# Time-mix phase: building the residual sum directly in the output tensor, with the matching bookkeeping in the heads phase

A Trainium2 kernel in raw Bass, reviewed for correctness before it was run.

## The reference

~~~python
import numpy as np
import jax
import jax.numpy as jnp
def _softmax(x, axis=-1):
    return jax.nn.softmax(x, axis=axis)
def _gelu(x):
    return jax.nn.gelu(x, approximate=True)
def _silu(x):
    return jax.nn.silu(x)
def _sigmoid(x):
    return jax.nn.sigmoid(x)
def _layernorm(x, axis=-1, eps=1e-05):
    m = jnp.mean(x, axis=axis, keepdims=True)
    v = jnp.var(x, axis=axis, keepdims=True)
    return (x - m) / jnp.sqrt(v + eps)
def _scatter_add(tgt, idx, src, axis=0):
    return tgt.at[idx].add(src)
def _segment_sum(src, seg, n):
    return jax.ops.segment_sum(src, seg, n)
kernel_name = 'mk_prb_d1_jaxref_r4_c1c510'
def setup_inputs(seed: int=0):
    np.random.seed(seed)
    _w = jnp.asarray
    def _L0_attn_setup():
        import jax, jax.numpy as jnp
        import numpy as np
        EPS = 1e-12
        def _ln(x, g, b):
            m = x.mean(-1, keepdims=True)
            v = x.var(-1, keepdims=True)
            return (x - m) / jnp.sqrt(v + EPS) * g + b
        def _shift(x):
            return jnp.pad(x[:, :-1], ((0, 0), (1, 0), (0, 0)))
        key = jax.random.key(seed)
        ks = jax.random.split(key, 20)
        B, T, H = (4, 512, 512)
        I = 4 * H
        f32 = jnp.float32
        def gamma(k):
            return 1.0 + 0.1 * jax.random.normal(k, (H,), f32)
        def beta(k):
            return 0.1 * jax.random.normal(k, (H,), f32)
        def w(k, i, o):
            return 0.02 * jax.random.normal(k, (i, o), f32)
        return {'x': jax.random.normal(ks[0], (B, T, H), f32), 'ln1_g': gamma(ks[1]), 'ln1_b': beta(ks[2]), 'ln2_g': gamma(ks[3]), 'ln2_b': beta(ks[4]), 'tm_g': gamma(ks[5]), 'tm_b': beta(ks[6]), 'time_decay': -(0.2 + jax.random.uniform(ks[7], (H,), f32)), 'time_first': jax.random.uniform(ks[8], (H,), f32), 'Wk': w(ks[9], H, H), 'Wv': w(ks[10], H, H), 'Wr': w(ks[11], H, H), 'Wo': w(ks[12], H, H), 'bo': jnp.zeros((H,), f32), 'cm_g': gamma(ks[13]), 'cm_b': beta(ks[14]), 'Wck': w(ks[15], H, I), 'Wcv': w(ks[16], I, H), 'Wcr': w(ks[17], H, H)}
    _L0_attn_in = _L0_attn_setup()
    def _L0_ffn_setup():
        import jax, jax.numpy as jnp
        import numpy as np
        B, S, HID = (2, 512, 512)
        NUM_HEADS = 16
        HEAD_DIM = HID // NUM_HEADS
        NUM_EXPERTS = 8
        TOP_K = 2
        INTER = 1024
        EPS = 1e-05
        def _rmsnorm(x, w, eps=EPS):
            return x * jax.lax.rsqrt(jnp.mean(x * x, axis=-1, keepdims=True) + eps) * w
        def _moe(x_flat, Wr, Wg, Wu, Wd):
            T = x_flat.shape[0]
            logits = x_flat @ Wr.T
            top_logits, top_idx = jax.lax.top_k(logits, TOP_K)
            probs = jax.nn.softmax(top_logits, axis=-1)
            cw = jnp.zeros((T, NUM_EXPERTS), x_flat.dtype)
            cw = cw.at[jnp.arange(T)[:, None], top_idx].add(probs)
            hg = jnp.einsum('eih,th->eti', Wg, x_flat)
            hu = jnp.einsum('eih,th->eti', Wu, x_flat)
            y = jnp.einsum('ehi,eti->eth', Wd, jax.nn.silu(hg) * hu)
            return jnp.einsum('eth,te->th', y, cw)
        key = jax.random.key(seed)
        ks = jax.random.split(key, 12)
        sd_h = 1.0 / np.sqrt(HID)
        sd_i = 1.0 / np.sqrt(INTER)
        return {'x': jax.random.normal(ks[0], (B, S, HID), jnp.float32), 'Wq': jax.random.normal(ks[1], (HID, HID), jnp.float32) * sd_h, 'Wk': jax.random.normal(ks[2], (HID, HID), jnp.float32) * sd_h, 'Wv': jax.random.normal(ks[3], (HID, HID), jnp.float32) * sd_h, 'Wo': jax.random.normal(ks[4], (HID, HID), jnp.float32) * sd_h, 'w_ln1': jnp.ones((HID,), jnp.float32), 'w_ln2': jnp.ones((HID,), jnp.float32), 'Wr': jax.random.normal(ks[5], (NUM_EXPERTS, HID), jnp.float32) * sd_h, 'Wg': jax.random.normal(ks[6], (NUM_EXPERTS, INTER, HID), jnp.float32) * sd_h, 'Wu': jax.random.normal(ks[7], (NUM_EXPERTS, INTER, HID), jnp.float32) * sd_h, 'Wd': jax.random.normal(ks[8], (NUM_EXPERTS, HID, INTER), jnp.float32) * sd_i}
    _L0_ffn_in = _L0_ffn_setup()
    _d = {'L0_attn_x': _L0_attn_in['x'], 'L0_attn_ln1_g': _L0_attn_in['ln1_g'], 'L0_attn_ln1_b': _L0_attn_in['ln1_b'], 'L0_attn_ln2_g': _L0_attn_in['ln2_g'], 'L0_attn_ln2_b': _L0_attn_in['ln2_b'], 'L0_attn_tm_g': _L0_attn_in['tm_g'], 'L0_attn_tm_b': _L0_attn_in['tm_b'], 'L0_attn_time_decay': _L0_attn_in['time_decay'], 'L0_attn_time_first': _L0_attn_in['time_first'], 'L0_attn_Wk': _L0_attn_in['Wk'], 'L0_attn_Wv': _L0_attn_in['Wv'], 'L0_attn_Wr': _L0_attn_in['Wr'], 'L0_attn_Wo': _L0_attn_in['Wo'], 'L0_attn_bo': _L0_attn_in['bo'], 'L0_attn_cm_g': _L0_attn_in['cm_g'], 'L0_attn_cm_b': _L0_attn_in['cm_b'], 'L0_attn_Wck': _L0_attn_in['Wck'], 'L0_attn_Wcv': _L0_attn_in['Wcv'], 'L0_attn_Wcr': _L0_attn_in['Wcr'], 'L0_ffn_Wq': _L0_ffn_in['Wq'], 'L0_ffn_Wk': _L0_ffn_in['Wk'], 'L0_ffn_Wv': _L0_ffn_in['Wv'], 'L0_ffn_Wo': _L0_ffn_in['Wo'], 'L0_ffn_w_ln1': _L0_ffn_in['w_ln1'], 'L0_ffn_w_ln2': _L0_ffn_in['w_ln2'], 'L0_ffn_Wr': _L0_ffn_in['Wr'], 'L0_ffn_Wg': _L0_ffn_in['Wg'], 'L0_ffn_Wu': _L0_ffn_in['Wu'], 'L0_ffn_Wd': _L0_ffn_in['Wd']}
    _x0 = _d['L0_attn_x']
    _d['L0_attn_x'] = jax.random.normal(jax.random.fold_in(jax.random.key(seed), 1), (4, 512, 512), dtype=_x0.dtype)
    del _x0
    return _d
def reference(L0_attn_x, L0_attn_ln1_g, L0_attn_ln1_b, L0_attn_ln2_g, L0_attn_ln2_b, L0_attn_tm_g, L0_attn_tm_b, L0_attn_time_decay, L0_attn_time_first, L0_attn_Wk, L0_attn_Wv, L0_attn_Wr, L0_attn_Wo, L0_attn_bo, L0_attn_cm_g, L0_attn_cm_b, L0_attn_Wck, L0_attn_Wcv, L0_attn_Wcr, L0_ffn_Wq, L0_ffn_Wk, L0_ffn_Wv, L0_ffn_Wo, L0_ffn_w_ln1, L0_ffn_w_ln2, L0_ffn_Wr, L0_ffn_Wg, L0_ffn_Wu, L0_ffn_Wd):
    def _L0_attn_ref(x, ln1_g, ln1_b, ln2_g, ln2_b, tm_g, tm_b, time_decay, time_first, Wk, Wv, Wr, Wo, bo, cm_g, cm_b, Wck, Wcv, Wcr):
        import jax, jax.numpy as jnp
        import numpy as np
        EPS = 1e-12
        def _ln(x, g, b):
            m = x.mean(-1, keepdims=True)
            v = x.var(-1, keepdims=True)
            return (x - m) / jnp.sqrt(v + EPS) * g + b
        def _shift(x):
            return jnp.pad(x[:, :-1], ((0, 0), (1, 0), (0, 0)))
        B, T, H = x.shape
        x1 = _ln(x, ln1_g, ln1_b)
        xln = _ln(x1, tm_g, tm_b)
        xs = _shift(xln)
        mix = xln * time_first + xs * (1.0 - time_first)
        v = xln @ Wv
        r = jax.nn.sigmoid(mix @ Wr)
        dec = jnp.exp(time_decay[None, :] * (T - 1 - jnp.arange(T))[:, None])
        vmix = jnp.einsum('bth,th->bh', v, dec)[:, None, :]
        time_out = r * (vmix @ Wo + bo)
        x2 = x + time_out
        xc = _ln(_ln(x2, ln2_g, ln2_b), cm_g, cm_b)
        xcs = _shift(xc)
        kc = jnp.square(jax.nn.relu(xcs @ Wck))
        vc = kc @ Wcv
        rc = jax.nn.sigmoid(xc @ Wcr)
        return x2 + rc * vc
    def _L0_ffn_ref(x, Wq, Wk, Wv, Wo, w_ln1, w_ln2, Wr, Wg, Wu, Wd):
        import jax, jax.numpy as jnp
        import numpy as np
        B, S, HID = (2, 512, 512)
        NUM_HEADS = 16
        HEAD_DIM = HID // NUM_HEADS
        NUM_EXPERTS = 8
        TOP_K = 2
        INTER = 1024
        EPS = 1e-05
        def _rmsnorm(x, w, eps=EPS):
            return x * jax.lax.rsqrt(jnp.mean(x * x, axis=-1, keepdims=True) + eps) * w
        def _moe(x_flat, Wr, Wg, Wu, Wd):
            T = x_flat.shape[0]
            logits = x_flat @ Wr.T
            top_logits, top_idx = jax.lax.top_k(logits, TOP_K)
            probs = jax.nn.softmax(top_logits, axis=-1)
            cw = jnp.zeros((T, NUM_EXPERTS), x_flat.dtype)
            cw = cw.at[jnp.arange(T)[:, None], top_idx].add(probs)
            hg = jnp.einsum('eih,th->eti', Wg, x_flat)
            hu = jnp.einsum('eih,th->eti', Wu, x_flat)
            y = jnp.einsum('ehi,eti->eth', Wd, jax.nn.silu(hg) * hu)
            return jnp.einsum('eth,te->th', y, cw)
        b, s, hid = x.shape
        residual = x
        xn = _rmsnorm(x, w_ln1)
        q = (xn @ Wq.T).reshape(b, s, NUM_HEADS, HEAD_DIM)
        k = (xn @ Wk.T).reshape(b, s, NUM_HEADS, HEAD_DIM)
        v = (xn @ Wv.T).reshape(b, s, NUM_HEADS, HEAD_DIM)
        scale = 1.0 / np.sqrt(HEAD_DIM)
        attn = jnp.einsum('bqhd,bkhd->bhqk', q, k) * scale
        causal = jnp.tril(jnp.ones((s, s), bool))
        attn = jnp.where(causal[None, None], attn, -jnp.inf)
        attn = jax.nn.softmax(attn, axis=-1)
        h = jnp.einsum('bhqk,bkhd->bqhd', attn, v).reshape(b, s, hid)
        x = residual + h @ Wo.T
        residual = x
        xn = _rmsnorm(x, w_ln2)
        moe_out = _moe(xn.reshape(-1, hid), Wr, Wg, Wu, Wd).reshape(b, s, hid)
        return residual + moe_out
    x = L0_attn_x
    xn = _layernorm(x, axis=-1)
    x = x + _L0_attn_ref(xn, L0_attn_ln1_g, L0_attn_ln1_b, L0_attn_ln2_g, L0_attn_ln2_b, L0_attn_tm_g, L0_attn_tm_b, L0_attn_time_decay, L0_attn_time_first, L0_attn_Wk, L0_attn_Wv, L0_attn_Wr, L0_attn_Wo, L0_attn_bo, L0_attn_cm_g, L0_attn_cm_b, L0_attn_Wck, L0_attn_Wcv, L0_attn_Wcr) + _L0_ffn_ref(xn, L0_ffn_Wq, L0_ffn_Wk, L0_ffn_Wv, L0_ffn_Wo, L0_ffn_w_ln1, L0_ffn_w_ln2, L0_ffn_Wr, L0_ffn_Wg, L0_ffn_Wu, L0_ffn_Wd)
    return x
_drawn_inputs = setup_inputs
def setup_inputs(seed=0):
    import zlib
    import numpy as np
    out = dict(_drawn_inputs(seed))
    spreads = {'L0_attn_bo': (0.0, 0.494), 'L0_ffn_w_ln1': (1.0, 0.6), 'L0_ffn_w_ln2': (1.0, 0.6)}
    factors = {'L0_attn_ln1_g': 8.0,
     'L0_attn_ln1_b': 6.775,
     'L0_attn_ln2_g': 8.0,
     'L0_attn_ln2_b': 8.0,
     'L0_attn_tm_g': 8.0,
     'L0_attn_tm_b': 5.715,
     'L0_attn_time_decay': 4.97,
     'L0_attn_time_first': 8.0,
     'L0_attn_Wr': 6.826,
     'L0_attn_cm_g': 8.0,
     'L0_attn_cm_b': 8.0,
     'L0_attn_Wcr': 6.846}
    for name, (base, spread) in spreads.items():
        noise = np.random.default_rng([zlib.crc32(name.encode()), seed]).standard_normal(out[name].shape)
        drawn = base * np.exp(spread * noise) if base else spread * noise
        out[name] = jnp.asarray(drawn.astype(out[name].dtype))
    for name, factor in factors.items():
        out[name] = (out[name] * factor).astype(out[name].dtype)
    return out
~~~

## The kernel before

This version passed the check below.

Parts that the change does not touch are left out, as marked.

~~~python
from contextlib import ExitStack
import concourse.bass as bass
from concourse import mybir
F32 = mybir.dt.float32
F32R = mybir.dt.float32r
BF16 = mybir.dt.bfloat16
ALU = mybir.AluOpType
ACT = mybir.ActivationFunctionType
AX = mybir.AxisListType
P = 128
B, S, H = 4, 512, 512
TT = S // P
HC = H // P
HEADS, HD = 16, 32
E = 8
I_CM = 2048
I_MOE = 1024
CH = 256
CK = CH // P
CHUNKS_E = I_MOE // CH
T_ALL = B * TT
TILE = 256
TP = TILE // P
UNITS = (2 * B * S - E) // P + E
WIDES = 16
NARROWS = UNITS - TP * WIDES
TILES = WIDES + NARROWS
TURN_SUBS = 2 * TP + 1
MAX_UNITS = B * S // P
ROUTE = 2 * TT * E + 2 * TT
TOKENS = B * S
SUBS = (NARROWS + 1) * TURN_SUBS
I32 = mybir.dt.int32
NEG = -1.0e30
LN_EPS = 1e-5
LN12_EPS = 1e-12
RMS_EPS = 1e-5
QK_SCALE = HD ** -0.5
# ... lines 39 to 44 left out
def time_mix_phase(nc, psum, ident, d):
    MOMENTS, AFFINE = 2 * TT + 2, 2 * TT
    STATS_A = 3 * MOMENTS + AFFINE
    STATS_C = 2 * MOMENTS + AFFINE
    signals = []
    with ExitStack() as ctx:
        def sb(name, shape, dt=F32):
            return ctx.enter_context(nc.sbuf_tensor("tm_" + name, shape, dt))
        def sem(name):
            signals.append(nc.alloc_semaphore(name="tm_" + name))
            return signals[-1]
        with ExitStack() as shared:
            w_stage = shared.enter_context(nc.sbuf_tensor("tm_w_stage", [P, 3, HC * H], F32))
# ... lines 58 to 71 left out
        x_in = sb("x_in", [P, TT, H])
        xn = sb("xn", [P, TT, H])
        t1 = sb("t1", [P, TT, H])
        xT = sb("xT", [P, HC, S + 2])
# ... lines 76 to 79 left out
        m_lo = sb("m_lo", [P, HC, S], F32R)
        x2 = sb("x2", [P, TT, H])
        xc_hi = sb("xc_hi", [P, HC, S], F32R)
        xc_lo = sb("xc_lo", [P, HC, S], F32R)
        vmix = sb("vmix", [P, HC])
        A, C = 0, 1
# ... lines 86 to 110 left out
        v_done = sem("v_done")
        vmix_step = sem("vmix_step")
        r_done = sem("r_done")
        r_ready = sem("r_ready")
        res_loaded = sem("res_loaded")
        x2_step = sem("x2_step")
        xc_hi_ready = sem("xc_hi_ready")
        xc_lo_ready = sem("xc_lo_ready")
        rc_done = sem("rc_done")
        rc_ready = sem("rc_ready")
        xn_out = sem("xn_out")
        x2_out = sem("x2_out")
        xc_out = sem("xc_out")
        rc_out = sem("rc_out")
        N_CONST = 6
        CONSTS = HC + 2
        R = TT + 1
        tokens = "(j p) h -> p j h"
        block = ctx.enter_context(nc.Block())
        @block.sync
        def _(sp):
            def load_x(b):
                sp.dma_start(x_in[:, :, :], d["x"][b].rearrange(tokens, p=P)).then_inc(x_loaded, 16)
            def xn_rows_out(b):
                sp.wait_ge(xn_ready, b * TT + TT)
                sp.dma_start(d["xn"][b].rearrange(tokens, p=P), xn[:, :, :]).then_inc(xn_out, 16)
            def xc_halves_out(b):
                sp.wait_ge(xc_hi_ready, b * HC + HC)
                sp.dma_start(d["xc_hi"][b], xc_hi[:, :, :].bitcast(F32)).then_inc(xc_out, 16)
                sp.wait_ge(xc_lo_ready, b * HC + HC)
                sp.dma_start(d["xc_lo"][b], xc_lo[:, :, :].bitcast(F32)).then_inc(xc_out, 16)
            def sequence(b, before, more, more2):
                sp.wait_ge(xn_out, b * 16 + 16)
                sp.dma_start(xn_res[:, :, :], d["xn"][b].rearrange(tokens, p=P)).then_inc(res_loaded, 16)
                if more:
                    xn_rows_out(b + 1)
                if more2:
                    load_x(b + 2)
                sp.wait_ge(x2_step, b * 2 * TT + 2 * TT)
                sp.dma_start(d["x2"][b].rearrange(tokens, p=P), x2[:, :, :]).then_inc(x2_out, 16)
                if before:
                    xc_halves_out(b - 1)
            load_x(0)
            sp.dma_start(vecs[:, :, :], d["vecs"]).then_inc(const_in, 16)
            for n in range(4):
                sp.dma_start(rows[:, n, :], d["rows"][n:n + 1, :].partition_broadcast(P)).then_inc(const_in, 16)
            sp.dma_start(bo_row[:, :], d["rows"][4:5, :]).then_inc(const_in, 16)
            for n in range(3):
                sp.dma_start(w_stage[:, n, :], d["w_tm"][n]).then_inc(w_in, 16)
            sp.dma_start(wo[:, :, :], d["w_tm"][3].rearrange("p (k n) -> p k n", k=HC)).then_inc(res_loaded, 16)
            xn_rows_out(0)
            load_x(1)
            sp.wait_ge(res_loaded, 16)
            sp.wait_ge(consts_ready, CONSTS)
            sp.wait_ge(w_lo_ready, 3)
            sequence(0, False, True, True)
            with sp.Fori(1, B - 2) as b:
                sequence(b, True, True, True)
            sequence(B - 2, True, True, False)
            sequence(B - 1, True, False, False)
            xc_halves_out(B - 1)
            sp.wait_ge(w_in, 16 * 3)
            sp.wait_ge(xn_out, 16 * B)
            sp.wait_ge(x2_out, 16 * B)
            sp.wait_ge(xc_out, 32 * (B + 1))
            sp.wait_ge(rc_out, 16 * (B + TT))
        @block.gpsimd
        def _(pool):
            pool.iota(steps_left[:, :], [[-1, S]], base=S - 1, channel_multiplier=0,
                      allow_small_or_imprecise_dtypes=True).then_inc(steps_ready, 1)
            pool.memset(minus_half[:, :], -0.5).then_inc(steps_ready, 1)
            pool.wait_ge(steps_ready, 2)
            def inverse_root(chain, at):
                pool.wait_ge(stat[chain], at + 2 * TT + 1)
                pool.tensor_tensor(rstd[:, chain, :], var_eps[:, chain, :], minus_half[:, :],
                                   ALU.pow).then_inc(rstd_ready[chain], 1)
            def low(dst, src, hi, hi_ready, first, step, ready):
                for c in range(HC):
                    pool.wait_ge(hi_ready, first + step * (c + 1))
                    pool.tensor_tensor(dst[:, c, :], src(c), hi[:, c, :].bitcast(F32), ALU.subtract).then_inc(ready, 1)
            def low_x(b):
                low(x_lo, lambda c: xT[:, c, 1:S + 1], x_hi, x_split, b * 2 * HC, 2, x_lo_ready)
            def low_mix(b):
                low(m_lo, lambda c: mix[:, c, :], m_hi, m_hi_ready, b * HC, 1, m_lo_ready)
            def low_xc(b, xcT):
                low(xc_lo, lambda c: xcT[:, c, :], xc_hi, xc_hi_ready, b * HC, 1, xc_lo_ready)
            def sequence(b, before, more):
                if before:
                    inverse_root(C, (b - 1) * STATS_C)
                if more:
                    inverse_root(A, (b + 1) * STATS_A)
                if before:
                    inverse_root(C, (b - 1) * STATS_C + MOMENTS + AFFINE)
                if more:
                    inverse_root(A, (b + 1) * STATS_A + MOMENTS)
                    inverse_root(A, (b + 1) * STATS_A + 2 * MOMENTS + AFFINE)
                if before:
                    low_xc(b - 1, xcT)
                if more:
                    low_x(b + 1)
                    low_mix(b + 1)
            inverse_root(A, 0)
            inverse_root(A, MOMENTS)
            inverse_root(A, 2 * MOMENTS + AFFINE)
            low_x(0)
            low_mix(0)
            sequence(0, False, True)
            with pool.Fori(1, B - 1) as b:
                sequence(b, True, True)
            sequence(B - 1, True, False)
            inverse_root(C, (B - 1) * STATS_C)
            inverse_root(C, (B - 1) * STATS_C + MOMENTS + AFFINE)
            low_xc(B - 1, mix)
        @block.scalar
        def _(act):
            def normed(dst, src, chain, at, ready):
                act.wait_ge(stat[chain], at + MOMENTS)
                for j in range(TT):
                    act.activation(dst[:, j, :], src[:, j, :], ACT.Identity, bias=nmr[:, chain, j:j + 1],
                                   scale=rstd[:, chain, j:j + 1]).then_inc(ready, 1)
            def norm_x(b):
                normed(xn, x_in, A, b * STATS_A, xn_ready)
            def norm_x1(b):
                normed(t1, t1, A, b * STATS_A + 2 * MOMENTS + AFFINE, norm_ready[A])
            def norm_x2(b):
                normed(t2, t2, C, b * STATS_C + MOMENTS + AFFINE, norm_ready[C])
# ... lines 237 to 255 left out
            def gate_r(b, before):
                if before:
                    act.wait_ge(x2_out, b * 16)
                for j in range(TT):
                    act.wait_ge(r_done, b * R + j + 1)
                    act.activation(x2[:, j, :], psum[HC + j][:, :], ACT.Sigmoid).then_inc(r_ready, 1)
            def gate_rc(b, rc, last=False):
                for j in range(TT):
                    act.wait_ge(rc_done, b * TT + j + 1)
                    act.activation(rc[:, j, :], psum[HC + j][:, :], ACT.Sigmoid).then_inc(rc_ready, 1)
                    if last:
                        act.wait_ge(rc_ready, b * TT + TT + j + 1)
                        act.dma_start(d["rc"][b][j * P:(j + 1) * P, :], rc[:, j, :]).then_inc(rc_out, 16)
                if not last:
                    act.wait_ge(rc_ready, b * TT + 2 * TT)
                    act.dma_start(d["rc"][b].rearrange(tokens, p=P), rc[:, :, :]).then_inc(rc_out, 16)
            def sequence(b, before, more):
                if more:
# ... lines 274 to 306 left out
        def _(dve):
# ... lines 308 to 335 left out
            def norm_xn(b):
                at = b * STATS_A + MOMENTS
                dve.wait_ge(xn_ready, b * TT + TT)
                moments(A, xn, at, LN12_EPS)
                scales(A, at, b * 3 + 1)
                affine_norm(A, t1, xn, R_G1, R_B1, at + MOMENTS)
                moments(A, t1, at + MOMENTS + AFFINE, LN12_EPS)
                scales(A, at + MOMENTS + AFFINE, b * 3 + 2)
            def first_moments_x2(b):
                moments(C, x2, b * STATS_C, LN12_EPS)
            def norm_x2(b):
                at = b * STATS_C
# ... lines 348 to 370 left out
            def residual(b):
                dve.wait_ge(r_done, b * R + R)
                for j in range(TT):
                    dve.wait_ge(r_ready, b * TT + j + 1)
                    dve.tensor_tensor(x2[:, j, :], x2[:, j, :], psum[0][:, :], ALU.mult).then_inc(x2_step, 1)
                dve.wait_ge(res_loaded, b * 16 + 32)
                for j in range(TT):
                    dve.wait_ge(x2_step, b * 2 * TT + j + 1)
                    dve.tensor_tensor(x2[:, j, :], x2[:, j, :], xn_res[:, j, :], ALU.add).then_inc(x2_step, 1)
                dve.wait_ge(x2_step, b * 2 * TT + 2 * TT)
            def sequence(b, before, more, more2):
                if more:
# ... lines 383 to 427 left out
        def _(pe):
# ... lines 429 to 460 left out
            def time_row(b):
# ... lines 462 to 464 left out
                pe.matmul(psum[0][:, :], lhsT=ones_row[:, :], rhs=bo_row[:, :], start=False,
                          stop=True).then_inc(r_done, 1)
            def rc(b):
                pe.wait_ge(xc_lo_ready, b * HC + HC)
                by_token(2, xc_hi, xc_lo, rc_done)
            def sequence(b, before, more):
# ... lines 471 to 478 left out
                if more:
                    pe.wait_ge(x2_step, b * 2 * TT + TT)
                    turn_x(b + 1)
                if before:
# ... lines 483 to 499 left out
class Router:
    MEMBER, SLOTS, DONE = 1, 38 + E, 50 + E
    MASKS, CONSTS = 5, 10
    def __init__(self, nc, ctx, routing):
        def sb(nm, shape, dt=F32):
            return ctx.enter_context(nc.sbuf_tensor("rt_" + nm, shape, dt))
# ... lines 506 to 553 left out
    def use(self, ctx, rank_bank, total_bank, raw):
        def sem(nm):
            return ctx.enter_context(self.nc.semaphore("rt_" + nm))
# ... lines 557 to 705 left out
def heads_phase(nc, psum, ident, causal, routing, first_tile, route, d):
    N = B * HEADS
    LAG = 5
    SLOTS = 8
    SET = 4
    PAIRS = HEADS // 2
    PAIR = 2 * HD
    V_SLOTS = 3
    O_SLOTS = 6
    RAW = 6
    STACK = 3 * HD
    DEEP = 4
    CHUNKS = I_CM // (DEEP * P)
    STEPS = N + LAG + 2
    FIRST_PROJ = HEADS + LAG + 1
    V_HI_COLS, V_HI_STEP, V_HI_TILE = 7 * HD, 4 * HD, 3 * HD
    V_LO_COLS, V_LO_STEP, V_LO_TILE = 3 * HD, 2 * HD, HD
    S_PARTS = (((3, 0),), ((2, 0), (0, 3 * P)), ((1, 0),))
    T_PARTS = (((0, 0),), ((3, 0), (1, P)), ((2, 0),))
    T_COLS = (512, 512, 256)
    T_AT = {0: 0, 3: S, 1: S + P, 2: 2 * S}
    PT_COLS = sum(T_COLS)
# ... lines 728 to 740 left out
    def step_of(k):
# ... lines 742 to 744 left out
        return STEPS
    order, fresh, slices = [], [], []
    def lay_out():
        placed = 0
        for m in range(DEEP):
            slices.append(("up", 0, 0, m))
        for n in range(B * CHUNKS):
            b, c = divmod(n, CHUNKS)
            downs = [("down", b, c, m) for m in range(DEEP)]
            block = []
            for m in range(DEEP):
                block.append(("up", b, c, m))
                here = len(order) + len(block)
                if m < DEEP - 1 and placed < B and step_of(here) >= HEADS * placed + FIRST_PROJ:
                    cut = m + 1
                    for i in range(cut):
                        mine = [("proj", placed, 0, q) for q in range(DEEP) if q * cut // DEEP == i]
                        fresh.append([len(slices) + q for q in range(len(mine))])
                        slices.extend(mine)
                    for i in range(DEEP):
                        block.append(("proj", placed, 0, i))
                        fresh.append([])
                    rest = DEEP - cut
# ... lines 768 to 776 left out
            for m in range(DEEP):
                block.append(downs[m])
                if n + 1 < B * CHUNKS:
                    fresh.append([len(slices)])
                    slices.append(("up", *divmod(n + 1, CHUNKS), m))
                else:
                    fresh.append([])
            order.extend(block)
        assert placed == B and len(fresh) == len(order) == B * 2 * DEEP * CHUNKS + B * TT
    lay_out()
    PIECES = len(order)
    ups_before = [sum(o[0] == "up" for o in order[:k]) for k in range(PIECES + 1)]
    sums_before = [k - ups_before[k] for k in range(PIECES + 1)]
    adds_before = [B + sum(o[0] == "proj" or o[0] == "down" and o[2] == CHUNKS - 1 for o in order[:k])
                   for k in range(PIECES + 1)]
    slice_at = {w: n for n, w in enumerate(slices)}
    proj_at = [order.index(("proj", b, 0, 0)) for b in range(B)]
    assert proj_at[B - 1] == pieces_before(STEPS)
    square_at, scale_at, turn_at, logits_at = {}, {}, {}, {}
    choose_at, odds_at, weigh_at = {}, {}, {}
    for b in range(B):
        k0 = proj_at[b]
        slow = 2 if b < B - 1 else 1
        for j in range(TT):
            square_at[k0 + 1 + j] = b, j
            scale_at[k0 + 2 + slow * j] = b, j
# ... lines 803 to 809 left out
    TAIL = proj_at[B - 1]
# ... lines 811 to 814 left out
    with ExitStack() as ctx:
        def sb(name, shape, dt=F32):
            return ctx.enter_context(nc.sbuf_tensor("hd_" + name, shape, dt))
        def sem(name):
            return ctx.enter_context(nc.semaphore("hd_" + name))
# ... lines 820 to 824 left out
        with ExitStack() as same:
            p_full, o, relu, a = (same.enter_context(nc.sbuf_tensor("hd_" + n, shape, F32)) for n, shape in (
# ... lines 827 to 902 left out
        xn_in = sem("xn_in")
        sq_ready = sem("sq_ready")
        mean_ready = sem("mean_ready")
        rstd_ready = sem("rstd_ready")
        norm_ready = sem("norm_ready")
        rows_out = [sem(f"rows_out{n}") for n in range(2)]
        rows_turned = sem("rows_turned")
        xT_ready = sem("xT_ready")
        logits_done = sem("logits_done")
        logits_taken = sem("logits_taken")
        routed = sem("routed")
        odds_ready = sem("odds_ready")
        x_out = sem("x_out")
        added = sem("added")
        table_filled = sem("table_filled")
        table_in = sem("table_in")
        sent = sem("sent")
        first_in = sem("first_in")
        first_rows = sem("first_rows")
        CONSTS = 6
        S_BANK, T_BANK = psum[0:2], psum[2:4]
        o_bank, misc_bank = psum[4], psum[7]
        def up_bank(k):
            return psum[4] if k >= TAIL and ups_before[k] % 2 else psum[5]
        def sum_bank(k):
            return psum[0] if k >= TAIL and sums_before[k] % 2 else psum[6]
        tokens = "(j p) h -> p j h"
        x_cols = slice(2, S + 2)
        def pieces(s):
# ... lines 932 to 934 left out
        def _(sp):
            def load_slice(w):
                kind, b, c, m = slices[w]
                src = {"up": d["w_up"][c * DEEP + m], "down": d["w_dn"][c * DEEP + m],
                       "proj": d["w_o"][m]}[kind]
                sp.dma_start(raw[:, w % RAW, :], src).then_inc(raw_in[w % RAW], 16)
            def load_slot(g):
# ... lines 942 to 950 left out
            def load_xn(b):
                sp.dma_start(xp[:, :, :], d["xn"][b].rearrange(tokens, p=P)).then_inc(xn_in, 16)
            def load_gate(b, j):
                n = b * TT + j
                sp.dma_start(gate[:, n % 2, :], d["rc"][b, j * P:(j + 1) * P, :]).then_inc(gate_in[n % 2], 16)
            load_slice(0)
            load_slot(0)
# ... lines 958 to 965 left out
                sp.wait_ge(w_lo_ready, w + 1)
                load_slice(w + RAW)
                load_slot(w + 2)
            sp.dma_start(vecs[:, :, :], d["vecs"]).then_inc(const_in, 16)
            sp.dma_start(wr[:, :, :], d["w_r"]).then_inc(const_in, 16)
            for g in range(DEEP + 2, SLOTS):
                load_slot(g)
            load_v(0)
            load_v(1)
            load_xn(0)
            for j in range(2):
                load_gate(0, j)
            for b in range(B):
                sp.dma_start(d["out"][b * S:(b + 1) * S, :].rearrange("(p r) h -> p (r h)", p=P),
                             d["x"][b].rearrange("(p r) h -> p (r h)", p=P)).then_inc(x_out, 16)
            def follow(k):
                for w in fresh[k]:
                    if w + RAW < len(slices):
                        sp.wait_ge(w_lo_ready, w + 1)
                        load_slice(w + RAW)
                kind, b, c, m = order[k]
                if kind == "up" and c == CHUNKS - 1 and m == DEEP - 1 and b + 1 < B:
                    sp.wait_ge(up_done, ups_before[k] + 1)
                    load_mix(b + 1)
                if kind == "down" and c == CHUNKS - 1 and b * TT + m + 2 < B * TT:
                    sp.wait_ge(gated, b * TT + m + 1)
                    load_gate(*divmod(b * TT + m + 2, TT))
            for s in range(STEPS):
# ... lines 994 to 1001 left out
                if s % HEADS == 0 and 2 * HEADS <= s:
                    b = s // HEADS - 1
                    sp.wait_ge(norm_ready, b * TT)
                    sp.wait_ge(added, 16 * adds_before[proj_at[b - 1] + TT])
                    load_xn(b)
            for k in range(TAIL, PIECES):
                follow(k)
                if k == proj_at[B - 1] + TT:
                    sp.wait_ge(turned_done, 3 * N)
                    sp.dma_start(first_tile[2][:, :, :], d["vecs"]).then_inc(first_in, 16)
            sp.wait_ge(sent, B * 32 * TT)
            sp.dma_start(routing[0][:, :, :], d["table"].rearrange("(p s) w -> p s w", p=P)).then_inc(table_in, 16)
            sp.wait_ge(route.step, route.DONE)
            e = sp.value_load(routing[1][0:1, 0:1], min_val=0, max_val=E - 1)
            sp.dma_start(first_tile[1][:, :], d["w_moe"][e * CHUNKS_E]).then_inc(first_in, 16)
            sp.wait_ge(first_in, 16 * 2)
            sp.wait_ge(first_rows, 16 * TP)
            sp.wait_ge(x_out, 16 * B)
            for n in range(2):
                sp.wait_ge(rows_out[n], 16 * B * TT // 2)
        @block.gpsimd
        def _(pool):
            pool.memset(v_hi[:, :, :, :].bitcast(F32), 0.0).then_inc(consts_ready, 1)
            pool.memset(v_lo[:, :, :, :].bitcast(F32), 0.0).then_inc(consts_ready, 1)
            pool.wait_ge(consts_ready, 2)
            for place in range(2):
                at = 2 * HD + place * V_HI_STEP
                pool.memset(v_hi[:, :, :, at:at + HD].bitcast(F32), 1.0).then_inc(consts_ready, 1)
            pool.iota(prefer[:, :], [[-1, E]], base=E, channel_multiplier=0,
                      allow_small_or_imprecise_dtypes=True).then_inc(consts_ready, 1)
            pool.memset(minus_half[:, :], -0.5).then_inc(consts_ready, 1)
            pool.wait_ge(consts_ready, CONSTS)
            pool.wait_ge(x_out, 16 * B)
            for b in range(B):
                pool.dma_start(d["out"][b * S:(b + 1) * S, :].rearrange("(p r) h -> p (r h)", p=P),
                               d["x2"][b].rearrange("(p r) h -> p r h", p=P), accum_op=ALU.add, max_dma_last_dim=4 * H).then_inc(added, 16)
            def add_rows(k, b, j, src):
                pool.wait_ge(added, 16 * adds_before[k])
                at = b * S + j * P
                pool.dma_start(d["out"][at:at + P, :], src[:, j, :], accum_op=ALU.add, max_dma_last_dim=4 * H).then_inc(added, 16)
            def cut(i, part):
                pool.wait_ge(exp_ready, 3 * i + part + 1)
                at = (0, S, 2 * S)[part]
                blocks = len(T_PARTS[part])
                pool.affine_select(out=p_full[:, i % 2, at:at + blocks * P], in_=p_full[:, i % 2, at:at + blocks * P],
                                   compare_op=ALU.is_ge, fill=0.0, base=0, pattern=[[0, blocks], [1, P]],
                                   channel_multiplier=-1).then_inc(cut_ready, 1)
            def inverse_root(k):
                if k in square_at:
                    b, j = square_at[k]
                    pool.wait_ge(mean_ready, b * TT + j + 1)
                    pool.tensor_tensor(rstd[:, j:j + 1], mean_sq[:, j:j + 1], minus_half[:, :], ALU.pow).then_inc(rstd_ready, 1)
            def add(k):
                kind, b, c, j = order[k]
                if kind == "proj":
                    pool.wait_ge(sum_taken, sums_before[k] + 1)
                    add_rows(k, b, j, xp)
                if kind == "down" and c == CHUNKS - 1:
                    pool.wait_ge(gated, b * TT + j + 1)
                    add_rows(k, b, j, acc)
# ... lines 1062 to 1079 left out
            for k in range(TAIL, PIECES):
# ... lines 1081 to 1089 left out
                if k == count_at + 2:
                    pool.wait_ge(table_filled, 16)
                    pool.wait_ge(route.step, route.SLOTS)
                    for b in range(B):
                        for t in range(TT):
                            for n in range(2):
                                pool.indirect_dma_start(
                                    out=d["table"],
                                    out_offset=bass.IndirectOffsetOnAxis(ap=route.places[:, n, b, t:t + 1], axis=0),
                                    in_=route.pair[:, n, b, t, :], in_offset=None).then_inc(sent, 16)
            pool.wait_ge(table_in, 16)
            for j in range(TP):
                pool.indirect_dma_start(
                    out=first_tile[0][:, j, :], out_offset=None, in_=d["rows_in"].rearrange("b s h -> (b s) h"),
                    in_offset=bass.IndirectOffsetOnAxis(ap=routing[0][:, j, 0:1], axis=0),
                    bounds_check=TOKENS - 1, oob_is_err=False).then_inc(first_rows, 16)
            pool.wait_ge(added, 16 * adds_before[PIECES])
        @block.scalar
        def _(act):
            def weight(w):
                kind, b, c, m = slices[w]
                act.wait_ge(raw_in[w % RAW], w // RAW * 16 + 16)
                if kind == "up":
                    n = (b * CHUNKS + c) * DEEP + m - DEEP
                    if n >= 0:
                        act.wait_ge(up_done, n + 1)
                    dst = up_hi[:, m, :, :].rearrange("p k n -> p (k n)")
                else:
                    k = order.index((kind, b, c, 0))
                    if sums_before[k]:
                        act.wait_ge(sum_done, sums_before[k])
                    dst = down_hi[:, m, :]
                act.activation(dst, raw[:, w % RAW, :], ACT.Copy).then_inc(w_hi_ready, 1)
            def begin(k):
                kind, b, c, m = order[k]
                if kind == "up":
                    n = ups_before[k]
# ... lines 1127 to 1141 left out
            def finish(k):
                kind, b, c, m = order[k]
                if kind == "up":
                    n = ups_before[k]
                    act.wait_ge(a_full, n + 1)
                    act.activation(a_hi[:, m, :], a[:, m, :], ACT.Copy).then_inc(a_hi_ready, 1)
                if k in square_at:
                    b, j = square_at[k]
                    act.wait_ge(sum_taken, sums_before[proj_at[b]] + j + 1)
                    if b or j:
                        act.wait_ge(sq_ready, b * TT + j)
                    act.activation(junk[:, :], xp[:, j, :], ACT.Square,
                                   accum_out=sq[:, j:j + 1]).then_inc(sq_ready, 1)
                if k in scale_at:
# ... lines 1156 to 1163 left out
                    act.wait_ge(norm_ready, n + 1)
                    act.dma_start(d["rows_in"][b, j * P:(j + 1) * P, :], rows[:, j % 2, :]).then_inc(rows_out[n % 2], 16)
                if k in odds_at:
                    b = odds_at[k]
# ... lines 1168 to 1243 left out
        def _(dve):
# ... lines 1245 to 1252 left out
            def begin(k):
# ... lines 1254 to 1262 left out
                if kind == "down" and c == 0:
                    if b:
                        dve.wait_ge(added, 16 * adds_before[order.index(("down", b - 1, CHUNKS - 1, m)) + 1])
                    dve.tensor_copy(acc[:, m, :], sum_bank(k)[:, :]).then_inc(sum_taken, 1)
                elif kind == "down":
# ... lines 1268 to 1412 left out
        def _(pe):
# ... lines 1414 to 1476 left out
            def total(k, left_hi, left_lo, j, ready):
# ... lines 1478 to 1488 left out
                last.then_inc(sum_done, 1)
            def down(k, b, c, j):
                def ready(q):
                    pe.wait_ge(w_lo_ready, slice_at["down", b, c, q] + 1)
                    pe.wait_ge(a_lo_ready, ups_before[k] - DEEP + q + 1)
                total(k, lambda q: a_hi[:, q, :], lambda q: a_lo[:, q, :], j, ready)
            def project(k, b, j):
                def ready(q):
                    pe.wait_ge(w_lo_ready, slice_at["proj", b, 0, q] + 1)
                    pe.wait_ge(o_lo_ready, b * HC + q + 1)
                total(k, lambda q: o_hi[:, (b * HC + q) % O_SLOTS, :], lambda q: o_lo[:, (b * HC + q) % O_SLOTS, :], j, ready)
# ... lines 1500 to 1566 left out
def experts_phase(nc, psum, ident, routing, first_tile, d):
    C = CHUNKS_E
    WU, WD = HC * CH, 2 * HC * CH
    WW = WD + CK * H
    TURNS = NARROWS
    WIDE_A, WIDE_B, NARROW = range(3)
    PER_TURN = 3 * C
    LAST = TILES * C - TURNS * PER_TURN
    JS = (TP, TP, 1)
    SUB_AT = (0, TP, 2 * TP)
    ADDED = 16 * TURN_SUBS
    ADDED_FIRST = ADDED
    TAKEN = 3
    table, experts = routing
    first_x, first_w, gain = first_tile
    with ExitStack() as ctx:
        def sb(nm, shape, dt=F32):
            return ctx.enter_context(nc.sbuf_tensor("ex_" + nm, shape, dt))
        def sem(nm):
            return ctx.enter_context(nc.semaphore("ex_" + nm))
# ... lines 1587 to 1629 left out
        UP_PARTS = (slice(0, WU), slice(WU, WD))
        DOWN = slice(WD, WW)
# ... lines 1632 to 1670 left out
        def _(pool):
# ... lines 1672 to 1676 left out
            def fetch(pos, turn, count):
                at = slice(SUB_AT[pos], SUB_AT[pos] + JS[pos])
                pool.tensor_copy(fetch_at[:, at, :],
                                 table[:, bass.ds(turn * TURN_SUBS + SUB_AT[pos], JS[pos]), :]).then_inc(fetch_at_ready, 1)
                pool.wait_ge(fetch_at_ready, count)
                pool.tensor_tensor(idle[:, 1:2], idle[:, 0:1], idle[:, 0:1], ALU.add)
# ... lines 1683 to 1698 left out
            def take_places(chunk):
                pos = chunk.pos
                at = slice(SUB_AT[pos], SUB_AT[pos] + JS[pos])
                pool.tensor_copy(add_at[:, at, :],
                                 table[:, bass.ds(chunk.turn * TURN_SUBS + SUB_AT[pos], JS[pos]), :]).then_inc(add_at_ready, 1)
            def step(chunk, more):
                ahead = chunk.next(2)
# ... lines 1706 to 1901 left out
        def _(pe):
# ... lines 1903 to 1945 left out
            def turn_a(chunk):
# ... lines 1947 to 1955 left out
                i.then_inc(a_turned, 1)
            def down(chunk):
                pe.wait_ge(wd_lo_ready, chunk.g + 1)
                if chunk.narrow:
# ... lines 1960 to 1994 left out
def project_phase(nc, psum, ident, d):
    N_W = 3
    with ExitStack() as ctx:
        def sb(name, shape, dt=F32):
            return ctx.enter_context(nc.sbuf_tensor("pj_" + name, shape, dt))
        def sem(name):
            return ctx.enter_context(nc.semaphore("pj_" + name))
# ... lines 2002 to 2044 left out
        def _(sp):
            def load_x(b):
                sp.dma_start(xn[:, :, :], d["xn"][b].rearrange(tokens, p=P)).then_inc(xn_loaded, 16)
            def features_out(src, which, groups, b, out):
                for part in range(HC):
# ... lines 2050 to 2080 left out
        def _(act):
            def squares(b):
                act.wait_ge(xn_loaded, b * 16 + 16)
                for j in range(TT):
                    act.activation(junk[:, j, :], xn[:, j, :], ACT.Square, accum_out=sq[:, j:j + 1]).then_inc(sq_ready, 1)
            def scaled(b):
                act.wait_ge(rstd_ready, b + 1)
                for j in range(TT):
                    act.activation(xn[:, j, :], xn[:, j, :], ACT.Copy, scale=rstd[:, j:j + 1]).then_inc(norm_ready, 1)
            def high_w(n):
                act.wait_ge(w_in[n], 16)
# ... lines 2092 to 2164 left out
        def _(pe):
            def turn(b):
                pe.wait_ge(norm_ready, b * TT + TT)
                for c in range(HC):
                    if b:
                        pe.wait_ge(q_lo_ready, (b - 1) * HC + c + 1)
                    for j in range(TT):
                        i = pe.transpose(psum[HC + c][:, j * P:(j + 1) * P], xn[:, j, c * P:(c + 1) * P], ident)
                    i.then_inc(x_turned, 1)
            def by_feature(n, b, bank, done):
# ... lines 2175 to 2204 left out
def constants(nc, ident, causal, d):
    with ExitStack() as ctx:
        filled = ctx.enter_context(nc.semaphore("c_filled"))
        block = ctx.enter_context(nc.Block())
        @block.gpsimd
        def _(pool):
            pool.memset(ident[:, :], 0.0).then_inc(filled, 1)
            pool.memset(causal[:, :], 0.0).then_inc(filled, 1)
            pool.wait_ge(filled, 2)
            pool.affine_select(out=ident[:, :], in_=ident[:, :], compare_op=ALU.not_equal, fill=1.0, base=0,
                               pattern=[[-1, P]], channel_multiplier=1).then_inc(filled, 1)
            pool.affine_select(out=causal[:, S - P:S], in_=causal[:, S - P:S], compare_op=ALU.is_ge, fill=NEG, base=0,
                               pattern=[[-1, P]], channel_multiplier=1).then_inc(filled, 1)
            pool.wait_ge(filled, 4)
def build(nc, d):
    for name, shape in (("xn", [B, S, H]), ("x2", [B, S, H]), ("rc", [B, S, H]), ("rows_in", [B, S, H]),
                        ("xc_hi", [B, P, HC, S]), ("xc_lo", [B, P, HC, S]),
                        ("qk", [B, HC, 3 * HD, HC, 2, S]), ("v", [B, P, TT, H])):
        d[name] = nc.dram_tensor("scratch_" + name, shape, F32, kind="Internal").ap()
    d["table"] = nc.dram_tensor("scratch_table", [P * SUBS, 2], I32, kind="Internal").ap()
    with ExitStack() as ctx:
        psum = [ctx.enter_context(nc.psum_tensor(f"bank{n}", [P, 512], F32)) for n in range(8)]
        ident = ctx.enter_context(nc.sbuf_tensor("ident", [P, P], F32))
        causal = ctx.enter_context(nc.sbuf_tensor("causal", [P, S], BF16))
        routing = (ctx.enter_context(nc.sbuf_tensor("table", [P, SUBS, 2], I32)),
                   ctx.enter_context(nc.sbuf_tensor("experts", [P, TILES], I32)))
        def first_tensors(scope, name):
            return (scope.enter_context(nc.sbuf_tensor(name + "_x", [P, TP, H], F32)),
                    scope.enter_context(nc.sbuf_tensor(name + "_w", [P, 2 * HC * CH + CK * H], F32)),
                    scope.enter_context(nc.sbuf_tensor(name + "_gain", [P, 8, HC], F32)))
# ... lines 2235 to 2243 left out
def kernel(**inputs):
# ... lines 2245 to 2248 left out
    def in_tiles(w):
        k = w.shape[0] // P
        return w.reshape(k, P, -1).transpose(1, 0, 2).reshape(P, -1)
    def up_chunks(w):
# ... lines 2253 to 2276 left out
    d = {n[3:]: nc.dram_tensor(n, a.shape, F32, kind="ExternalInput").ap() for n, a in arrays.items()}
    d["out"] = nc.dram_tensor("out", [TOKENS + TILE, H], F32, kind="ExternalOutput").ap()
# ... lines 2279 to 2282 left out
~~~

## The change

The change removes the `x2` scratch tensor and its round trip through DRAM. In the time-mix phase the sync engine copies each batch of `x` into `out`. The Pool engine then adds `x2` from SBUF with an accumulating DMA once that copy and the residual are complete. The heads phase no longer copies `x` or adds `x2`, so its count of adds starts from zero and its first rows can be added at once.

~~~diff
--- before.py
+++ after.py
@@ -119,8 +119,9 @@
         rc_done = sem("rc_done")
         rc_ready = sem("rc_ready")
         xn_out = sem("xn_out")
         x2_out = sem("x2_out")
+        x_copied = sem("x_copied")
         xc_out = sem("xc_out")
         rc_out = sem("rc_out")
         N_CONST = 6
         CONSTS = HC + 2
@@ -145,10 +146,11 @@
                 if more:
                     xn_rows_out(b + 1)
                 if more2:
                     load_x(b + 2)
+                sp.dma_start(d["out"][bass.ds(b * S, S), :].rearrange("(p r) h -> p (r h)", p=P),
+                             d["x"][b].rearrange("(p r) h -> p (r h)", p=P)).then_inc(x_copied, 16)
                 sp.wait_ge(x2_step, b * 2 * TT + 2 * TT)
-                sp.dma_start(d["x2"][b].rearrange(tokens, p=P), x2[:, :, :]).then_inc(x2_out, 16)
                 if before:
                     xc_halves_out(b - 1)
             load_x(0)
             sp.dma_start(vecs[:, :, :], d["vecs"]).then_inc(const_in, 16)
@@ -170,9 +172,9 @@
             sequence(B - 1, True, False, False)
             xc_halves_out(B - 1)
             sp.wait_ge(w_in, 16 * 3)
             sp.wait_ge(xn_out, 16 * B)
-            sp.wait_ge(x2_out, 16 * B)
+            sp.wait_ge(x_copied, 16 * B)
             sp.wait_ge(xc_out, 32 * (B + 1))
             sp.wait_ge(rc_out, 16 * (B + TT))
         @block.gpsimd
         def _(pool):
@@ -193,10 +195,16 @@
             def low_mix(b):
                 low(m_lo, lambda c: mix[:, c, :], m_hi, m_hi_ready, b * HC, 1, m_lo_ready)
             def low_xc(b, xcT):
                 low(xc_lo, lambda c: xcT[:, c, :], xc_hi, xc_hi_ready, b * HC, 1, xc_lo_ready)
+            def add_x2(b):
+                pool.wait_ge(x_copied, b * 16 + 16)
+                pool.wait_ge(x2_step, b * 2 * TT + 2 * TT)
+                pool.dma_start(d["out"][bass.ds(b * S, S), :].rearrange(tokens, p=P), x2[:, :, :], accum_op=ALU.add,
+                               max_dma_last_dim=4 * H).then_inc(x2_out, 16)
             def sequence(b, before, more):
                 if before:
+                    add_x2(b - 1)
                     inverse_root(C, (b - 1) * STATS_C)
                 if more:
                     inverse_root(A, (b + 1) * STATS_A)
                 if before:
@@ -217,11 +225,13 @@
             sequence(0, False, True)
             with pool.Fori(1, B - 1) as b:
                 sequence(b, True, True)
             sequence(B - 1, True, False)
+            add_x2(B - 1)
             inverse_root(C, (B - 1) * STATS_C)
             inverse_root(C, (B - 1) * STATS_C + MOMENTS + AFFINE)
             low_xc(B - 1, mix)
+            pool.wait_ge(x2_out, 16 * B)
         @block.scalar
         def _(act):
             def normed(dst, src, chain, at, ready):
                 act.wait_ge(stat[chain], at + MOMENTS)
@@ -786,9 +796,9 @@
     lay_out()
     PIECES = len(order)
     ups_before = [sum(o[0] == "up" for o in order[:k]) for k in range(PIECES + 1)]
     sums_before = [k - ups_before[k] for k in range(PIECES + 1)]
-    adds_before = [B + sum(o[0] == "proj" or o[0] == "down" and o[2] == CHUNKS - 1 for o in order[:k])
+    adds_before = [sum(o[0] == "proj" or o[0] == "down" and o[2] == CHUNKS - 1 for o in order[:k])
                    for k in range(PIECES + 1)]
     slice_at = {w: n for n, w in enumerate(slices)}
     proj_at = [order.index(("proj", b, 0, 0)) for b in range(B)]
     assert proj_at[B - 1] == pieces_before(STEPS)
@@ -911,9 +921,8 @@
         logits_done = sem("logits_done")
         logits_taken = sem("logits_taken")
         routed = sem("routed")
         odds_ready = sem("odds_ready")
-        x_out = sem("x_out")
         added = sem("added")
         table_filled = sem("table_filled")
         table_in = sem("table_in")
         sent = sem("sent")
@@ -974,11 +983,8 @@
             load_v(1)
             load_xn(0)
             for j in range(2):
                 load_gate(0, j)
-            for b in range(B):
-                sp.dma_start(d["out"][b * S:(b + 1) * S, :].rearrange("(p r) h -> p (r h)", p=P),
-                             d["x"][b].rearrange("(p r) h -> p (r h)", p=P)).then_inc(x_out, 16)
             def follow(k):
                 for w in fresh[k]:
                     if w + RAW < len(slices):
                         sp.wait_ge(w_lo_ready, w + 1)
@@ -1015,9 +1021,8 @@
             e = sp.value_load(routing[1][0:1, 0:1], min_val=0, max_val=E - 1)
             sp.dma_start(first_tile[1][:, :], d["w_moe"][e * CHUNKS_E]).then_inc(first_in, 16)
             sp.wait_ge(first_in, 16 * 2)
             sp.wait_ge(first_rows, 16 * TP)
-            sp.wait_ge(x_out, 16 * B)
             for n in range(2):
                 sp.wait_ge(rows_out[n], 16 * B * TT // 2)
         @block.gpsimd
         def _(pool):
@@ -1030,14 +1035,11 @@
             pool.iota(prefer[:, :], [[-1, E]], base=E, channel_multiplier=0,
                       allow_small_or_imprecise_dtypes=True).then_inc(consts_ready, 1)
             pool.memset(minus_half[:, :], -0.5).then_inc(consts_ready, 1)
             pool.wait_ge(consts_ready, CONSTS)
-            pool.wait_ge(x_out, 16 * B)
-            for b in range(B):
-                pool.dma_start(d["out"][b * S:(b + 1) * S, :].rearrange("(p r) h -> p (r h)", p=P),
-                               d["x2"][b].rearrange("(p r) h -> p r h", p=P), accum_op=ALU.add, max_dma_last_dim=4 * H).then_inc(added, 16)
             def add_rows(k, b, j, src):
-                pool.wait_ge(added, 16 * adds_before[k])
+                if adds_before[k]:
+                    pool.wait_ge(added, 16 * adds_before[k])
                 at = b * S + j * P
                 pool.dma_start(d["out"][at:at + P, :], src[:, j, :], accum_op=ALU.add, max_dma_last_dim=4 * H).then_inc(added, 16)
             def cut(i, part):
                 pool.wait_ge(exp_ready, 3 * i + part + 1)
@@ -2216,9 +2218,9 @@
             pool.affine_select(out=causal[:, S - P:S], in_=causal[:, S - P:S], compare_op=ALU.is_ge, fill=NEG, base=0,
                                pattern=[[-1, P]], channel_multiplier=1).then_inc(filled, 1)
             pool.wait_ge(filled, 4)
 def build(nc, d):
-    for name, shape in (("xn", [B, S, H]), ("x2", [B, S, H]), ("rc", [B, S, H]), ("rows_in", [B, S, H]),
+    for name, shape in (("xn", [B, S, H]), ("rc", [B, S, H]), ("rows_in", [B, S, H]),
                         ("xc_hi", [B, P, HC, S]), ("xc_lo", [B, P, HC, S]),
                         ("qk", [B, HC, 3 * HD, HC, 2, S]), ("v", [B, P, TT, H])):
         d[name] = nc.dram_tensor("scratch_" + name, shape, F32, kind="Internal").ap()
     d["table"] = nc.dram_tensor("scratch_table", [P * SUBS, 2], I32, kind="Internal").ap()
~~~

## The check

The check is the build for the chip, then a run in the instruction-level simulator with its race detector on. The run must end, and the outputs must be finite and agree with the reference within bounds. The ways it can end:

A. it passes
B. a data race: two accesses to the same memory (SBUF, PSUM or DRAM) that nothing orders, a PSUM bank conflict among them
C. a semaphore race: a wait that different increments can meet, or an increment or clear that is not ordered with a wait and can change what the wait sees
D. deadlock or hang: instructions wait on each other for ever, whether the build finds the cycle, the simulator stops, or the run times out
E. NaN or inf turns up in an output or on the way
F. wrong values: finite, but they differ from the reference by more than the check allows
G. a read of memory that was never written or still holds another tile's data, or an access out of bounds
H. the build refuses the kernel: no space, an operand or instruction that the hardware rules do not allow, or a check of the builder such as low-precision accumulation
I. the chip stops the program with an error

## The review, before the run

**`out` in DRAM.** For each batch the writers are the sync copy and then Pool's accumulate. `pool.wait_ge(x_copied, b * 16 + 16)` is meant to order the two. The later adds come in the next phases, after `pool.wait_ge(x2_out, 16 * B)` and the end of the block. Batches use disjoint rows, and `bass.ds(b * S, S)` stays below row 2048 of 2304.

**`x2` in SBUF.** Pool's DMA reads it after `x2_step >= b*8 + 8`. The next writer is `gate_r(b+1)`, which waits for `x2_out >= (b+1)*16`. Add b+1 needs `x2_step` of batch b+1, so it comes after that wait. `x2_out` therefore has one DMA in flight at a time. Safe.

**Deadlock.** `add_x2(b-1)` stands just before `inverse_root(C, (b-1) * STATS_C)`, which already needed the finished `x2`. Sync issues copy b-1 before its own `x2_step` wait. Ahead of that copy it waits for `xn_ready` of batch b, whose inverse root Pool finished in the previous sequence. No cycle.

**`x_copied`, trip by trip.** Four copies increment it by 16 each. Pool waits for 16, 32, 48 and 64. Sync waits only at the end, for 64. The Trainium skill's DMA page says completion is not FIFO per issuing engine, and that two DMAs in flight on one semaphore can satisfy a wait meant for the first. So each copy must be issued only after the previous copy is known to have finished.

- Copy 1 (sync loop, b=1) follows `xn_rows_out(2)`, which waits for `xn_ready >= 12`. That needs Pool's `inverse_root(A, 2*STATS_A)` in its sequence 1, after `add_x2(0)` waited for 16. Ordered.
- Copy 2 follows `xn_rows_out(3)`, waiting for `xn_ready >= 16`. That needs Pool's sequence 2, after `add_x2(1)` waited for 32. Ordered.
- Copy 3 comes from `sequence(B - 1, True, False, False)`. With `more` false, `xn_rows_out` is skipped. Since issuing copy 2, sync has waited for `x2_step >= 24`, `xc_hi_ready >= 8`, `xc_lo_ready >= 8` and `xn_out >= 64`. None of these depends on copy 2 or on Pool's `add_x2(2)`.

Copies 2 and 3 can therefore be in flight together. Pool's wait for 48 in its `sequence(B - 1, True, False)` can be met with the help of increments from copy 3 while copy 2 is still writing rows 1024 to 1535. The accumulate would then touch those rows during the copy.

The overlap with Pool's wait is also likely in time. After `low_xc(1)`, which releases sync, Pool still has `low_x(3)` and `low_mix(3)` to do before it reaches this wait.

The old code avoided this pattern. `sp.wait_ge(res_loaded, 16)` completes the `wo` load before the first `xn_res` load on the same semaphore. `raw_in`, `gate_in` and `rows_out` are split per slot. The old `x_out` had four copies in flight, but was waited on only for its total. This tail copy deserves the least trust.

**Heads phase.** `adds_before` drops by B, matching the B adds removed. Visible users of `added` index through the same list. `if adds_before[k]` skips the first wait, and the time-mix phase already closed `x2_out`. The visible uses of `x_out` and `d["x2"]` are gone. Safe as shown.

**Build.** Dynamic slices with `bass.ds` are already used in the experts phase, and accumulating Pool DMAs with `max_dma_last_dim=4 * H` already exist. An accumulate with a loop-register offset is new here, a small risk. Both sides are [128, 4, 512] float32.

**Numerics and uninitialised reads.** The order x, then x2, then projections is unchanged. The accumulate reads rows that the copy wrote, apart from the ordering hole above.

A 23%, B 9%, C 61%, D 1%, E 0.5%, F 1%, G 0.5%, H 3.5%, I 0.5%

Forecast: C

## The result

The version failed with a semaphore race.

~~~text
SemaphoreRace: Pool (I-306) waits for semaphore $134 tm_x_copied >= 48, which can be met by SP (I-123) (incremented it to 48) and also by SP (I-131) (incremented it to 64): on hardware the wait may pass after either.
~~~

## The repair

A later version passed the same check. Against the failing version:

~~~diff
--- before.py
+++ after.py
@@ -141,18 +141,20 @@
                 sp.wait_ge(xc_lo_ready, b * HC + HC)
                 sp.dma_start(d["xc_lo"][b], xc_lo[:, :, :].bitcast(F32)).then_inc(xc_out, 16)
             def sequence(b, before, more, more2):
                 sp.wait_ge(xn_out, b * 16 + 16)
                 sp.dma_start(xn_res[:, :, :], d["xn"][b].rearrange(tokens, p=P)).then_inc(res_loaded, 16)
                 if more:
                     xn_rows_out(b + 1)
                 if more2:
                     load_x(b + 2)
+                if before:
+                    sp.wait_ge(x_copied, b * 16)
                 sp.dma_start(d["out"][bass.ds(b * S, S), :].rearrange("(p r) h -> p (r h)", p=P),
                              d["x"][b].rearrange("(p r) h -> p (r h)", p=P)).then_inc(x_copied, 16)
                 sp.wait_ge(x2_step, b * 2 * TT + 2 * TT)
                 if before:
                     xc_halves_out(b - 1)
             load_x(0)
             sp.dma_start(vecs[:, :, :], d["vecs"]).then_inc(const_in, 16)
             for n in range(4):
                 sp.dma_start(rows[:, n, :], d["rows"][n:n + 1, :].partition_broadcast(P)).then_inc(const_in, 16)
~~~

## Why

**The fault.** All four copies of `x` into `out` increment one semaphore: `d["x"][b].rearrange("(p r) h -> p (r h)", p=P)).then_inc(x_copied, 16)`. Pool waits for each one separately with `pool.wait_ge(x_copied, b * 16 + 16)`. A wait for 48 means "copy 2 has landed" only if copy 3 cannot add to the count before then. In the failing version nothing ensures that.

**Placing the message by its values.** The copies take the semaphore to 16, 32, 48 and 64.
- SP (I-123), which raised it to 48, is the third copy, issued in `sequence(B - 2, True, True, False)`, b = 2.
- SP (I-131), which raised it to 64, is the fourth copy, issued in `sequence(B - 1, True, False, False)`, b = 3.
- Pool (I-306), waiting for 48, is `add_x2(2)`, called from Pool's `sequence(B - 1, True, False)`.

**Why only this wait.** The earlier copies are held back by a side effect of `xn_rows_out(b + 1)`, which stands before the copy under `if more:`.
- Copy 1 comes after `xn_ready >= 12`. That rests on Pool's `inverse_root(A, 2 * STATS_A)`, which comes after `add_x2(0)` in Pool's program.
- Copy 2 comes after `xn_ready >= 16`, and so after `add_x2(1)` in the same way.

Part of this chain runs through vector and scalar code that is left out. It agrees with the run, which reports no race for the waits on 16 or 32.

In the last sequence `more` is False, so that wait is missing. Between issuing copy 2 and copy 3, sync waits only for:
- `x2_step >= 24`
- `xc_hi_ready >= 8`
- `xc_lo_ready >= 8`
- `xn_out >= 64`

The latest Pool work among these is `low_xc(1)`, in Pool's sequence 2. That comes before `add_x2(2)`. None of the four depends on copy 2 landing. Copies 2 and 3 can therefore be in flight together, and partial increments from copy 3 can make up what copy 2 still lacks. The wait for 64 is safe, since it needs every increment of all four copies.

**The repair.** Its one addition, `if before: sp.wait_ge(x_copied, b * 16)`, stands directly before the copy. For b = 3 sync waits for 48, so all of copies 0 to 2 have landed before copy 3 is issued. The count then cannot pass 48 until Pool's condition is really true.

This is a cure and not a silencing, because it removes the overlap itself. The wait is met by sync's own earlier copies and needs nothing from Pool, so it adds no cycle. Its values for b = 1 and b = 2 (16 and 32) repeat an order that already held through Pool. Guarding only b = 3 should be enough (not run). A separate semaphore per copy would be another way (not run).

**Not involved.** The repair leaves these as they were, and the repaired version passed:
- the new `adds_before` base and `if adds_before[k]`
- the removal of `x_out` and of scratch `x2`
- the accumulating DMA with its `bass.ds` offset
- the reuse of `x2` guarded by `x2_out`

**Not settled.** The message shows that the wait is ambiguous. It does not show that copy 2 was unfinished when Pool passed in this run, nor what the output was.

## On a chip

It can do harm on a chip: the Trainium skill's DMA page reports on trn2 that, with two DMAs in flight on one semaphore, the later one's early engine completions can satisfy the wait meant for the earlier one. Pool's accumulate could then run while copy 2 is still writing rows 1024 to 1535 of `out`, and the same page says a plain DMA's write that lands between an accumulate's read and its write of the same bytes is lost. How often copy 2 would still be in flight at that point is not shown.

## The review in hindsight

The review forecast C and named the exact wait, for 48 in Pool's last sequence, met by copy 3 in place of copy 2.

The deciding step was to treat `x_copied` trip by trip and ask, for each copy, which wait held it back until the one before had landed. That showed the order of copies 1 and 2 to be borrowed from `xn_rows_out`. The review then saw that "With `more` false, `xn_rows_out` is skipped" and listed sync's four remaining waits with numbers, finding that none depends on copy 2. The comparison with the old `x_out`, waited on only for its total, explained why four copies on one semaphore had been harmless before.

One sentence goes further than the code: "The overlap with Pool's wait is also likely in time." The code shows that copy 3 may be issued before Pool reaches its wait. It does not show that copy 2 would still be running then, and the forecast did not need it.

## What to carry to other kernels

When several DMAs increment one semaphore and a consumer waits for each in turn, find the line that keeps DMA n+1 from being issued before DMA n has landed; issue order on one engine does not do it. Check the peeled first and last trips separately, because an order that comes from an unrelated wait disappears when a flag such as `more` turns that wait off. A wait for the grand total cannot be met early by a later DMA's increments, where a wait for a partial count can. So when a change goes from the first to the second, check for each partial wait that an ordering wait or a semaphore per DMA in flight stands behind it.
